# Tail of the factorization-machine kernel re-split into four column blocks, with quarter-row totals and a new interleaving of the closing work on all engines

A Trainium2 kernel in raw Bass, reviewed for correctness before it was run.

## The reference

~~~python
import numpy as np
import jax
import jax.numpy as jnp
def _softmax(x, axis=-1):
    return jax.nn.softmax(x, axis=axis)
def _gelu(x):
    return jax.nn.gelu(x, approximate=True)
def _silu(x):
    return jax.nn.silu(x)
def _sigmoid(x):
    return jax.nn.sigmoid(x)
def _layernorm(x, axis=-1, eps=1e-05):
    m = jnp.mean(x, axis=axis, keepdims=True)
    v = jnp.var(x, axis=axis, keepdims=True)
    return (x - m) / jnp.sqrt(v + eps)
def _scatter_add(tgt, idx, src, axis=0):
    return tgt.at[idx].add(src)
def _segment_sum(src, seg, n):
    return jax.ops.segment_sum(src, seg, n)
kernel_name = 'mk_rec_standalone_d1_rec_r8_199663'
def setup_inputs(seed: int=0):
    np.random.seed(seed)
    _w = jnp.asarray
    def _rec_inputs():
        import jax
        import jax.numpy as jnp
        _rk = jax.random.key(seed)
        r_input_data = jax.random.uniform(jax.random.fold_in(_rk, 1), (1024, 12500), jnp.float32, 0.0, 1)
        return r_input_data
    r_input_data = _rec_inputs()
    def _L0_rec_setup():
        import jax, jax.numpy as jnp
        import numpy as np
        B, N_DIMS, EMBED_DIM = (1024, 12500, 16)
        H1, H2 = (128, 64)
        def _xavier(key, shape):
            fan_in, fan_out = (shape[-1], shape[-2] if len(shape) > 1 else shape[-1])
            lim = jnp.sqrt(6.0 / (fan_in + fan_out)).astype(jnp.float32)
            return jax.random.uniform(key, shape, jnp.float32, -lim, lim)
        key = jax.random.key(seed)
        ks = jax.random.split(key, 9)
        input_data = jax.random.uniform(ks[0], (B, N_DIMS), jnp.float32)
        W_lin = _xavier(ks[1], (1, N_DIMS))
        b_lin = jnp.zeros((1,), jnp.float32)
        factors = _xavier(ks[2], (N_DIMS, EMBED_DIM))
        W1 = _xavier(ks[3], (H1, EMBED_DIM))
        b1 = jnp.zeros((H1,), jnp.float32)
        W2 = _xavier(ks[4], (H2, H1))
        b2 = jnp.zeros((H2,), jnp.float32)
        W3 = _xavier(ks[5], (1, H2))
        b3 = jnp.zeros((1,), jnp.float32)
        return {'input_data': input_data, 'W_lin': W_lin, 'b_lin': b_lin, 'factors': factors, 'W1': W1, 'b1': b1, 'W2': W2, 'b2': b2, 'W3': W3, 'b3': b3}
    _L0_rec_all = _L0_rec_setup()
    _L0_rec_in = {k: v for k, v in _L0_rec_all.items() if k in ('W_lin', 'b_lin', 'factors', 'W1', 'b1', 'W2', 'b2', 'W3', 'b3')}
    del _L0_rec_all
    return {'r_input_data': r_input_data, 'L0_rec_W_lin': _L0_rec_in['W_lin'], 'L0_rec_b_lin': _L0_rec_in['b_lin'], 'L0_rec_factors': _L0_rec_in['factors'], 'L0_rec_W1': _L0_rec_in['W1'], 'L0_rec_b1': _L0_rec_in['b1'], 'L0_rec_W2': _L0_rec_in['W2'], 'L0_rec_b2': _L0_rec_in['b2'], 'L0_rec_W3': _L0_rec_in['W3'], 'L0_rec_b3': _L0_rec_in['b3']}
def reference(r_input_data, L0_rec_W_lin, L0_rec_b_lin, L0_rec_factors, L0_rec_W1, L0_rec_b1, L0_rec_W2, L0_rec_b2, L0_rec_W3, L0_rec_b3):
    import jax
    import jax.numpy as jnp
    def _L0_rec_ref(input_data, W_lin, b_lin, factors, W1, b1, W2, b2, W3, b3):
        import jax, jax.numpy as jnp
        import numpy as np
        B, N_DIMS, EMBED_DIM = (1024, 12500, 16)
        H1, H2 = (128, 64)
        def _xavier(key, shape):
            fan_in, fan_out = (shape[-1], shape[-2] if len(shape) > 1 else shape[-1])
            lim = jnp.sqrt(6.0 / (fan_in + fan_out)).astype(jnp.float32)
            return jax.random.uniform(key, shape, jnp.float32, -lim, lim)
        x_reg = input_data @ W_lin.T + b_lin
        emb = input_data @ factors
        sum_squared = jnp.square(emb.sum(axis=1))
        squared_sum = (jnp.square(input_data) @ jnp.square(factors)).sum(axis=1)
        h = jax.nn.relu(emb @ W1.T + b1)
        h = jax.nn.relu(h @ W2.T + b2)
        dnn_out = h @ W3.T + b3
        x = x_reg + 0.5 * (sum_squared - squared_sum)[:, None] + dnn_out
        x = 0.5 + jax.nn.sigmoid(x) * 5.0
        return x.squeeze()
    y = _L0_rec_ref(r_input_data, L0_rec_W_lin, L0_rec_b_lin, L0_rec_factors, L0_rec_W1, L0_rec_b1, L0_rec_W2, L0_rec_b2, L0_rec_W3, L0_rec_b3)
    return y
_drawn_inputs = setup_inputs
def setup_inputs(seed=0):
    import zlib
    import numpy as np
    out = dict(_drawn_inputs(seed))
    spreads = {'L0_rec_b1': (0.0, 2.0), 'L0_rec_b2': (0.0, 2.0)}
    factors = {'L0_rec_W2': 4.11,
     'r_input_data': 2.809,
     'L0_rec_W_lin': 8.0,
     'L0_rec_factors': 3.77,
     'L0_rec_W1': 4.883}
    for name, (base, spread) in spreads.items():
        noise = np.random.default_rng([zlib.crc32(name.encode()), seed]).standard_normal(out[name].shape)
        drawn = base * np.exp(spread * noise) if base else spread * noise
        out[name] = jnp.asarray(drawn.astype(out[name].dtype))
    for name, factor in factors.items():
        out[name] = (out[name] * factor).astype(out[name].dtype)
    return out
~~~

## The kernel before

This version passed the check below.

~~~python
from contextlib import ExitStack
import concourse.bass as bass
from concourse import mybir
ALU = mybir.AluOpType
ACT = mybir.ActivationFunctionType
AX = mybir.AxisListType
F32 = mybir.dt.float32
BF16 = mybir.dt.bfloat16
B, N, EMB = 1024, 12500, 16
H1, H2 = 128, 64
P = 128
LIN = EMB + 1
WZ = LIN + 1
REST = N % P
HALF = B // 2
CHUNKS = 8
RING = 4
ENDS = 32
ALL = (N - REST) // P
GROUPS = (ALL - 1) // CHUNKS
END_GROUPS = ENDS // CHUNKS
TOTAL = 2 * GROUPS - END_GROUPS
ROUNDS = (GROUPS // RING, (GROUPS - END_GROUPS) // RING)
W_END = ALL - ENDS
assert GROUPS % RING == 0 and (ALL - 1) % CHUNKS == 0 and END_GROUPS == RING
BY_DVE = 3
BY_ACT = (3, 2)
PITCH = CHUNKS * HALF + 64
BLOCKS = ((0, 512), (512, 320), (832, 192))
PIECES = ((1, 0, (2, 2), (2, 2)), (1, 8, (2, 2), (2, 2)), (1, 16, (2, 2), (2, 2)), (1, 24, (2, 2), (2, 2)),
          (2, 0, (2, 2), (2, 2)), (2, 8, (2, 2), (2, 2)), (2, 16, (2, 2), (2, 2)), (2, 24, (2, 2), (2,)),
          (2, 30, (2,), ()))
C_W1 = 0
C_W2 = C_W1 + H1
C_B1 = C_W2 + H2
C_B2 = C_B1 + 1
C_W3 = C_B2 + 1
C_BLIN = C_W3 + 2
C_B3 = C_BLIN + 1
C_SE = C_B3 + 1
C_SX = C_SE + 1
C_HALF = C_SX + 1
C_ALL = C_HALF + 2
HD_P = ALL * LIN
HD_L = HD_P + C_ALL
HD = HD_L + LIN
def fm_kernel(nc, head, x_first, x_rest, x_groups, x_end, out):
    with ExitStack() as ctx:
        def sb(name, shape, dt=F32):
            return ctx.enter_context(nc.sbuf_tensor(name, shape, dt))
        def bank(name):
            return ctx.enter_context(nc.psum_tensor(name, [P, HALF], F32))
        def sem(name):
            return ctx.enter_context(nc.semaphore(name))
        hd = sb("hd", [P, HD])
        xf = sb("xf", [P, B])
        xl = sb("xl", [P, B])
        xr = sb("xr", [P, RING, CHUNKS, HALF])
        sqf = sb("sqf", [P, B])
        sql = sb("sql", [P, B])
        sq = sb("sq", [P, RING, CHUNKS, HALF])
        fsq = sb("fsq", [P, ALL, EMB])
        fsql = sb("fsql", [P, EMB])
        s_all = sb("s_all", [P, ALL])
        wr = sb("wr", [P, RING, CHUNKS, LIN])
        wz = sb("wz", [P, RING, CHUNKS, WZ])
        ws = sb("ws", [P, ENDS + 2, WZ])
        bias = sb("bias", [P, 1])
        zero = sb("zero", [P, HALF], BF16)
        lin = sb("lin", [P, B])
        rest = sb("rest", [P, BLOCKS[2][1]])
        qs = sb("qs", [P, BLOCKS[2][1]])
        h1 = sb("h1", [P, B])
        h2 = sb("h2", [P, HALF])
        gsq = sb("gsq", [P, HALF])
        sg = sb("sg", [P, HALF])
        y = sb("y", [P, HALF])
        warm = sb("warm", [P, 1])
        w = hd[:, 0:HD_P].rearrange("p (c k) -> p c k", k=LIN)
        pr = hd[:, HD_P:HD_L]
        wl = hd[:, HD_L:HD]
        p_lin = [bank("p_lin0"), bank("p_lin1")]
        p_sq = bank("p_sq")
        p_tot = [bank("p_tot0"), bank("p_tot1")]
        p_h1 = [bank("p_h10"), bank("p_h11")]
        p_h2 = bank("p_h2")
        hd_landed = sem("hd_landed")
        first_landed = sem("first_landed")
        rest_landed = sem("rest_landed")
        x_landed = [sem(f"x_landed{s}") for s in range(RING)]
        end_landed = [sem(f"end_landed{i}") for i in range(len(PIECES))]
        y_stored = sem("y_stored")
        zero_set = sem("zero_set")
        pads_set = sem("pads_set")
        fsq_ready = sem("fsq_ready")
        s_ready = sem("s_ready")
        bias_ready = sem("bias_ready")
        ws_ready = sem("ws_ready")
        wr_ready = sem("wr_ready")
        wz_ready = sem("wz_ready")
        first_squared = sem("first_squared")
        rest_squared = sem("rest_squared")
        act_squared = sem("act_squared")
        dve_squared = sem("dve_squared")
        sq_used = sem("sq_used")
        act_end_squared = sem("act_end_squared")
        dve_end_squared = sem("dve_end_squared")
        rest_copied = sem("rest_copied")
        squares_done = sem("squares_done")
        qs_ready = sem("qs_ready")
        nb = range(len(BLOCKS))
        p_lin_done = [sem(f"p_lin_done{k}") for k in nb]
        lin_ready = [sem(f"lin_ready{k}") for k in nb]
        p_h1_done = [sem(f"p_h1_done{k}") for k in nb]
        h1a_ready = [sem(f"h1a_ready{k}") for k in nb]
        h1b_ready = [sem(f"h1b_ready{k}") for k in nb]
        p_h2_done = [sem(f"p_h2_done{k}") for k in nb]
        h2_ready = [sem(f"h2_ready{k}") for k in nb]
        p_es_done = [sem(f"p_es_done{k}") for k in nb]
        gsq_ready = [sem(f"gsq_ready{k}") for k in nb]
        p_tot_done = [sem(f"p_tot_done{k}") for k in nb]
        sg_ready = [sem(f"sg_ready{k}") for k in nb]
        y_ready = [sem(f"y_ready{k}") for k in nb]
        block = ctx.enter_context(nc.Block())
        def half(h):
            return slice(h * HALF, (h + 1) * HALF)
        def cols(k):
            c, n = BLOCKS[k]
            return slice(c, c + n)
        def part(k, u):
            c, n = BLOCKS[k]
            return slice(c + u * n // 2, c + (u + 1) * n // 2)
        def row(k):
            c, n = BLOCKS[k]
            return slice(c // 2, (c + n) // 2)
        def tot_bank(k):
            return p_tot[k % 2]
        def width(i):
            return BLOCKS[PIECES[i][0]][1]
        def piece(a, i, c, n):
            at = ENDS * (BLOCKS[PIECES[i][0]][0] - HALF)
            return a[:, at + c * width(i):at + (c + n) * width(i)]
        xe = xr[:, :].rearrange("p s c b -> p (s c b)")
        sq_end = sq[:, :].rearrange("p s c b -> p (s c b)")
        def chunks(i):
            return sum(PIECES[i][2]) + sum(PIECES[i][3])
        def last_slot(i):
            k, c = PIECES[i][:2]
            return (ENDS * (BLOCKS[k][0] - HALF) + (c + chunks(i)) * BLOCKS[k][1] - 1) // (CHUNKS * HALF)
        def act_count(i, j):
            return sum(len(q[2]) for q in PIECES[:i]) + j + 1
        def dve_count(i, j):
            return sum(len(q[3]) for q in PIECES[:i]) + j + 1
        @block.sync
        def _(sp):
            sp.dma_start(hd[:, :], head).then_inc(hd_landed, 16)
            sp.dma_start(xf[:, :], x_first).then_inc(first_landed, 16)
            sp.dma_start(xl[0:REST, :], x_rest).then_inc(rest_landed, 16)
            for s in range(RING):
                sp.dma_start(xr[:, s].rearrange("p c b -> p (c b)"), x_groups[s, :, 0:CHUNKS * HALF]).then_inc(x_landed[s], 16)
            with sp.Fori(1, sum(ROUNDS)) as r:
                for s in range(RING):
                    sp.wait_ge(sq_used, RING * r + s + 1)
                    sp.dma_start(xr[:, s].rearrange("p c b -> p (c b)"),
                                 x_groups[bass.ds(RING * r + s, 1), :, 0:CHUNKS * HALF].rearrange("g p n -> (g p) n")
                                 ).then_inc(x_landed[s], 16)
            at = 0
            for i in range(len(PIECES)):
                c, n = PIECES[i][1], chunks(i)
                rows = x_end[at:at + P * n * width(i)].rearrange("(p m) -> p m", p=P)
                sp.wait_ge(sq_used, TOTAL + last_slot(i) + 1)
                sp.dma_start(piece(xe, i, c, n), rows).then_inc(end_landed[i], 16)
                at += P * n * width(i)
            for k in range(3):
                sp.wait_ge(y_ready[k], 1)
                sp.dma_start(out[cols(k)].rearrange("(u b) -> u b", u=2), y[64:P:32, row(k)]).then_inc(y_stored, 16)
            sp.wait_ge(y_stored, 48)
        @block.gpsimd
        def _(pool):
            nc.gpsimd.memset(wz[:, :, :, :], 0.0).then_inc(pads_set, 1)
            nc.gpsimd.memset(ws[:, :, :], 0.0).then_inc(pads_set, 1)
            nc.gpsimd.memset(gsq[:, :], 0.0).then_inc(pads_set, 1)
            pool.wait_ge(hd_landed, 16)
            pool.wait_ge(pads_set, 2)
            pool.wait_ge(s_ready, 1)
            nc.gpsimd.tensor_copy(ws[:, 0, LIN:WZ], s_all[:, 0:1]).then_inc(ws_ready, 1)
            nc.gpsimd.tensor_copy(ws[:, 1:ENDS + 1, LIN:WZ].rearrange("p c k -> p (c k)"),
                                  s_all[:, W_END:ALL]).then_inc(ws_ready, 1)
            def place(g, s, at):
                pool.wait_ge(sq_used, g + 1)
                nc.gpsimd.tensor_copy(wr[:, bass.ds(s, 1), :, :].rearrange("p s c k -> p (s c) k"),
                                      w[:, bass.ds(at, CHUNKS), :]).then_inc(wr_ready, 1)
                nc.gpsimd.tensor_copy(wz[:, bass.ds(s, 1), :, LIN:WZ].rearrange("p s c k -> p (s c k)"),
                                      s_all[:, bass.ds(at, CHUNKS)]).then_inc(wz_ready, 1)
            with pool.Fori(0, ROUNDS[0]) as r:
                with pool.Fori(0, RING) as s:
                    place(RING * r + s, s, 1 + CHUNKS * (RING * r + s))
            with pool.Fori(0, ROUNDS[1]) as r:
                with pool.Fori(0, RING) as s:
                    place(GROUPS + RING * r + s, s, 1 + CHUNKS * (RING * r + s))
        @block.scalar
        def _(act):
            act.wait_ge(zero_set, 1)
            nc.scalar.activation(warm[:, :], zero[:, 0:1], ACT.Sigmoid)
            act.wait_ge(first_landed, 16)
            nc.scalar.activation(sqf[:, :], xf[:, :], ACT.Square).then_inc(first_squared, 1)
            def squares(r, s):
                act.wait_ge(x_landed[s], 16 * (r + 1))
                act.wait_ge(sq_used, RING * r + s + 1)
                c = BY_DVE
                for n in BY_ACT:
                    nc.scalar.activation(sq[:, s, c:c + n, :], xr[:, s, c:c + n, :],
                                         ACT.Square).then_inc(act_squared, 1)
                    c += n
            def square_end(i):
                c = PIECES[i][1]
                act.wait_ge(end_landed[i], 16)
                for n in PIECES[i][2]:
                    nc.scalar.activation(piece(sq_end, i, c, n), piece(xe, i, c, n),
                                         ACT.Square).then_inc(act_end_squared, 1)
                    c += n
            def copy_lin(k, u):
                nc.scalar.copy(lin[:, part(k, u)], p_lin[k][:, u * BLOCKS[k][1] // 2:(u + 1) * BLOCKS[k][1] // 2]
                               ).then_inc(lin_ready[k], 1)
            def layer1(k):
                act.wait_ge(p_h1_done[k], 1)
                nc.scalar.activation(h1[:, part(k, 0)], p_h1[0][:, 0:BLOCKS[k][1] // 2], ACT.Relu,
                                     bias=pr[:, C_B1:C_B1 + 1]).then_inc(h1a_ready[k], 1)
            def embedding_square(k):
                act.wait_ge(p_es_done[k], 1)
                nc.scalar.activation(gsq[0:64, row(k)], tot_bank(k)[0:64, row(k)], ACT.Square).then_inc(gsq_ready[k], 1)
            def sigmoid(k):
                act.wait_ge(p_tot_done[k], 1)
                nc.scalar.activation(sg[64:P, row(k)], tot_bank(k)[64:P, row(k)], ACT.Sigmoid,
                                     bias=bias[64:P, :]).then_inc(sg_ready[k], 1)
            with act.Fori(0, ROUNDS[0]) as r:
                for s in range(RING):
                    squares(r, s)
            act.wait_ge(sq_used, RING + GROUPS)
            copy_lin(0, 0)
            copy_lin(0, 1)
            layer1(0)
            act.wait_ge(pads_set, 3)
            embedding_square(0)
            act.wait_ge(bias_ready, 1)
            sigmoid(0)
            with act.Fori(ROUNDS[0], sum(ROUNDS)) as r:
                for s in range(RING):
                    squares(r, s)
            for i in range(4):
                square_end(i)
            square_end(4)
            act.wait_ge(p_lin_done[1], 1)
            copy_lin(1, 0)
            copy_lin(1, 1)
            layer1(1)
            nc.scalar.copy(rest[:, :], p_lin[1][:, BLOCKS[1][1]:HALF]).then_inc(rest_copied, 1)
            square_end(5)
            embedding_square(1)
            square_end(6)
            square_end(7)
            square_end(8)
            sigmoid(1)
            embedding_square(2)
            act.wait_ge(squares_done, 1)
            nc.scalar.copy(qs[:, :], p_sq[:, 0:BLOCKS[2][1]]).then_inc(qs_ready, 1)
            sigmoid(2)
        @block.vector
        def _(dve):
            nc.vector.memset(zero[:, :], 0.0).then_inc(zero_set, 1)
            dve.wait_ge(hd_landed, 16)
            nc.vector.scalar_tensor_tensor(fsq[:, :, :], w[:, :, 0:EMB], -0.5, w[:, :, 0:EMB],
                                           ALU.mult, ALU.mult).then_inc(fsq_ready, 1)
            nc.vector.scalar_tensor_tensor(fsql[0:REST, :], wl[0:REST, 0:EMB], -0.5, wl[0:REST, 0:EMB],
                                           ALU.mult, ALU.mult).then_inc(fsq_ready, 1)
            dve.wait_ge(fsq_ready, 2)
            nc.vector.tensor_reduce(s_all[:, :], fsq[:, :, :], AX.X, ALU.add).then_inc(s_ready, 1)
            dve.wait_ge(pads_set, 2)
            nc.vector.tensor_reduce(ws[0:REST, ENDS + 1, LIN:WZ], fsql[0:REST, :], AX.X, ALU.add).then_inc(s_ready, 1)
            nc.vector.tensor_tensor(bias[:, :], pr[:, C_BLIN:C_BLIN + 1], pr[:, C_B3:C_B3 + 1],
                                    ALU.add).then_inc(bias_ready, 1)
            dve.wait_ge(rest_landed, 16)
            nc.vector.tensor_tensor(sql[0:REST, :], xl[0:REST, :], xl[0:REST, :], ALU.mult).then_inc(rest_squared, 1)
            def squares(r, s):
                dve.wait_ge(x_landed[s], 16 * (r + 1))
                dve.wait_ge(sq_used, RING * r + s + 1)
                nc.vector.tensor_tensor(sq[:, s, 0:BY_DVE, :], xr[:, s, 0:BY_DVE, :], xr[:, s, 0:BY_DVE, :],
                                        ALU.mult).then_inc(dve_squared, 1)
            def square_end(i):
                c = PIECES[i][1] + sum(PIECES[i][2])
                dve.wait_ge(end_landed[i], 16)
                for n in PIECES[i][3]:
                    nc.vector.tensor_tensor(piece(sq_end, i, c, n), piece(xe, i, c, n), piece(xe, i, c, n),
                                            ALU.mult).then_inc(dve_end_squared, 1)
                    c += n
            def copy_block(k):
                dve.wait_ge(p_lin_done[k], 1)
                nc.vector.tensor_tensor(lin[:, cols(k)], p_lin[0][:, 0:BLOCKS[k][1]], rest[:, :],
                                        ALU.add).then_inc(lin_ready[k], 1)
            def layer1(k, bank, n):
                at = BLOCKS[k][0] + BLOCKS[k][1] - n
                nc.vector.tensor_scalar(h1[:, at:at + n], bank[:, 0:n], pr[:, C_B1:C_B1 + 1], 0.0,
                                        ALU.add, ALU.max).then_inc(h1b_ready[k], 1)
            def layer2(k):
                dve.wait_ge(p_h2_done[k], 1)
                nc.vector.tensor_scalar(h2[:, row(k)], p_h2[:, row(k)], pr[:, C_B2:C_B2 + 1], 0.0,
                                        ALU.add, ALU.max).then_inc(h2_ready[k], 1)
            def scale(k):
                dve.wait_ge(sg_ready[k], 1)
                nc.vector.tensor_scalar(y[64:P, row(k)], sg[64:P, row(k)], 5.0, 0.5,
                                        ALU.mult, ALU.add).then_inc(y_ready[k], 1)
            with dve.Fori(0, ROUNDS[0]) as r:
                for s in range(RING):
                    squares(r, s)
            dve.wait_ge(p_h1_done[0], 2)
            layer1(0, p_h1[1], BLOCKS[0][1] // 2)
            layer2(0)
            scale(0)
            with dve.Fori(ROUNDS[0], sum(ROUNDS)) as r:
                for s in range(RING):
                    squares(r, s)
            for i in range(5):
                square_end(i)
            dve.wait_ge(p_h1_done[1], 2)
            layer1(1, p_h1[1], BLOCKS[1][1] // 2)
            square_end(5)
            layer2(1)
            square_end(6)
            square_end(7)
            dve.wait_ge(rest_copied, 1)
            copy_block(2)
            dve.wait_ge(p_h1_done[2], 1)
            layer1(2, p_h1[0], BLOCKS[2][1])
            scale(1)
            layer2(2)
            scale(2)
        @block.tensor
        def _(pe):
            def add_mm(out, lhsT, rhs):
                return nc.tensor.matmul(out, lhsT, rhs, start=False, stop=False, skip_group_check=True)
            def clear(ps):
                return nc.tensor.matmul(ps, zero[:, 0:P], zero[:, 0:ps.shape[1]], start=True, stop=False,
                                        skip_group_check=True)
            pe.wait_ge(zero_set, 1)
            for ps in (*p_lin, p_sq, *p_tot):
                mm = clear(ps[:, :])
            mm.then_inc(sq_used, RING)
            def quad(ps, t, m, c, n):
                return ps[32 * (t % 4):32 * (t % 4) + m, c:c + n]
            pe.wait_ge(hd_landed, 16)
            pe.wait_ge(first_landed, 16)
            for h in range(2):
                add_mm(quad(p_lin[h], 0, LIN, 0, HALF), w[:, 0, :], xf[:, half(h)])
            pe.wait_ge(rest_landed, 16)
            for h in range(2):
                add_mm(quad(p_lin[h], 1, LIN, 0, HALF), wl[0:REST, :], xl[0:REST, half(h)])
            pe.wait_ge(ws_ready, 1)
            pe.wait_ge(first_squared, 1)
            for h in range(2):
                add_mm(quad(p_lin[h], 2, WZ, 0, HALF), ws[:, 0, :], sqf[:, half(h)])
            pe.wait_ge(s_ready, 2)
            pe.wait_ge(rest_squared, 1)
            for h in range(2):
                add_mm(quad(p_lin[h], 3, WZ, 0, HALF), ws[0:REST, ENDS + 1, :], sql[0:REST, half(h)])
            def multiply(r, s, h):
                pe.wait_ge(x_landed[s], 16 * (r + 1))
                pe.wait_ge(wr_ready, RING * r + s + 1)
                for c in range(CHUNKS):
                    add_mm(quad(p_lin[h], c, LIN, 0, HALF), wr[:, s, c, :], xr[:, s, c, :])
            def add_squares(r, s, h):
                g = RING * r + s
                pe.wait_ge(wz_ready, g + 1)
                pe.wait_ge(dve_squared, g + 1)
                pe.wait_ge(act_squared, len(BY_ACT) * g + 1)
                for c in range(BY_DVE + BY_ACT[0]):
                    add_mm(quad(p_lin[h], c, WZ, 0, HALF), wz[:, s, c, :], sq[:, s, c, :])
                pe.wait_ge(act_squared, len(BY_ACT) * g + 2)
                for c in range(BY_DVE + BY_ACT[0], CHUNKS):
                    mm = add_mm(quad(p_lin[h], c, WZ, 0, HALF), wz[:, s, c, :], sq[:, s, c, :])
                mm.then_inc(sq_used, 1)
            def multiply_end(i):
                k, c0 = PIECES[i][:2]
                bank = p_lin[1] if k == 1 else p_lin[0]
                pe.wait_ge(end_landed[i], 16)
                for c in range(c0, c0 + chunks(i)):
                    mm = add_mm(quad(bank, c, LIN, 0, width(i)), w[:, W_END + c, :], piece(xe, i, c, 1))
                return mm
            def add_squares_end(i):
                k, c, by_act, by_dve = PIECES[i]
                bank = p_lin[1] if k == 1 else p_sq
                d = c + sum(by_act)
                def add(c, n):
                    for j in range(c, c + n):
                        mm = add_mm(quad(bank, j, WZ, 0, width(i)), ws[:, 1 + j, :], piece(sq_end, i, j, 1))
                    return mm
                for j in range(len(by_act)):
                    pe.wait_ge(act_end_squared, act_count(i, j))
                    mm = add(c, by_act[j])
                    c += by_act[j]
                    if j < len(by_dve):
                        pe.wait_ge(dve_end_squared, dve_count(i, j))
                        mm = add(d, by_dve[j])
                        d += by_dve[j]
                return mm
            def first_layer(bank, n, rhs):
                for t in range(4):
                    mm = nc.tensor.matmul(bank[32 * t:32 * t + 32, 0:n], pr[:, C_W1 + 32 * t:C_W1 + 32 * t + 32], rhs,
                                          start=True, stop=True, skip_group_check=True)
                return mm
            def layer1(k):
                for u in range(2):
                    pe.wait_ge(lin_ready[k], u + 1)
                    if k:
                        pe.wait_ge((h1a_ready if u == 0 else h1b_ready)[k - 1], 1)
                    first_layer(p_h1[u], BLOCKS[k][1] // 2, lin[:, part(k, u)]).then_inc(p_h1_done[k], 1)
            def terms(k):
                for u in range(2):
                    mm = add_mm(tot_bank(k)[32 * u:32 * u + 1, row(k)], pr[:, C_SE:C_SE + 1], lin[:, part(k, u)])
                mm.then_inc(p_es_done[k], 1)
                for u in range(2):
                    add_mm(tot_bank(k)[64 + 32 * u:65 + 32 * u, row(k)], pr[:, C_SX:C_SX + 1], lin[:, part(k, u)])
            def layer2(k):
                if k:
                    pe.wait_ge(h2_ready[k - 1], 1)
                for t in range(4):
                    mm = nc.tensor.matmul(p_h2[32 * t:32 * t + 32, row(k)],
                                          pr[:, C_W2 + t % 2 * 32:C_W2 + t % 2 * 32 + 32], h1[:, part(k, t // 2)],
                                          start=True, stop=True, skip_group_check=True)
                mm.then_inc(p_h2_done[k], 1)
            def embedding_square(k):
                pe.wait_ge(gsq_ready[k], 1)
                for u in range(2):
                    mm = add_mm(tot_bank(k)[64 + 32 * u:65 + 32 * u, row(k)], pr[:, C_HALF + u:C_HALF + u + 1],
                                gsq[:, row(k)])
                return mm
            def layer3(k):
                pe.wait_ge(h2_ready[k], 1)
                for u in range(2):
                    mm = add_mm(tot_bank(k)[64 + 32 * u:65 + 32 * u, row(k)], pr[:, C_W3 + u:C_W3 + u + 1],
                                h2[:, row(k)])
                return mm
            with pe.Fori(0, ROUNDS[0]) as r:
                for s in range(RING):
                    multiply(r, s, 0)
                    add_squares(r, s, 0)
            layer1(0)
            clear(p_lin[0][:, 0:BLOCKS[2][1]])
            terms(0)
            pe.wait_ge(h1a_ready[0], 1)
            pe.wait_ge(h1b_ready[0], 1)
            layer2(0)
            pe.wait_ge(pads_set, 3)
            embedding_square(0)
            layer3(0).then_inc(p_tot_done[0], 1)
            with pe.Fori(ROUNDS[0], sum(ROUNDS)) as r:
                for s in range(RING):
                    multiply(r, s, 1)
                    add_squares(r, s, 1)
            pe.wait_ge(ws_ready, 2)
            for i in range(3):
                multiply_end(i)
                add_squares_end(i)
            multiply_end(3)
            add_squares_end(3).then_inc(p_lin_done[1], 1)
            multiply_end(4)
            layer1(1)
            add_squares_end(4)
            multiply_end(5)
            terms(1)
            pe.wait_ge(h1a_ready[1], 1)
            pe.wait_ge(h1b_ready[1], 1)
            layer2(1)
            add_squares_end(5)
            multiply_end(6)
            multiply_end(7)
            multiply_end(8).then_inc(p_lin_done[2], 1)
            add_squares_end(6)
            pe.wait_ge(lin_ready[2], 1)
            first_layer(p_h1[0], BLOCKS[2][1], lin[:, cols(2)]).then_inc(p_h1_done[2], 1)
            embedding_square(1)
            layer3(1).then_inc(p_tot_done[1], 1)
            pe.wait_ge(sg_ready[0], 1)
            terms(2)
            pe.wait_ge(h1b_ready[2], 1)
            layer2(2)
            add_squares_end(7)
            add_squares_end(8).then_inc(squares_done, 1)
            embedding_square(2)
            pe.wait_ge(qs_ready, 1)
            n = BLOCKS[2][1] // 2
            for u in range(2):
                add_mm(tot_bank(2)[64 + 32 * u:65 + 32 * u, row(2)], pr[:, C_SX:C_SX + 1], qs[:, u * n:(u + 1) * n])
            layer3(2).then_inc(p_tot_done[2], 1)
def kernel(r_input_data, L0_rec_W_lin, L0_rec_b_lin, L0_rec_factors, L0_rec_W1, L0_rec_b1, L0_rec_W2, L0_rec_b2,
           L0_rec_W3, L0_rec_b3):
    import numpy as np
    import concourse.bacc as bacc
    from concourse.bass_utils import run_bass_kernel_spmd
    f32 = np.float32
    xT = np.asarray(r_input_data).T
    x_first = np.ascontiguousarray(xT[:P])
    x_rest = np.ascontiguousarray(xT[P:P + REST])
    chunks = xT[P + REST:].reshape(ALL - 1, P, B)
    x_groups = np.zeros((TOTAL, P, PITCH), f32)
    for g in range(TOTAL):
        h, c = g // GROUPS, CHUNKS * (g % GROUPS)
        x_groups[g, :, :CHUNKS * HALF] = chunks[c:c + CHUNKS, :, h * HALF:(h + 1) * HALF].transpose(1, 0, 2).reshape(P, -1)
    ends = chunks[ALL - 1 - ENDS:]
    x_end = np.concatenate([ends[c:c + sum(a) + sum(d), :, BLOCKS[k][0]:sum(BLOCKS[k])].transpose(1, 0, 2).ravel()
                            for k, c, a, d in PIECES])
    wrow = np.concatenate([np.asarray(L0_rec_factors), np.asarray(L0_rec_W_lin).T], axis=1)
    head = np.zeros((P, HD), f32)
    head[:, :LIN] = wrow[:P]
    head[:, LIN:HD_P] = wrow[P + REST:].reshape(ALL - 1, P, LIN).transpose(1, 0, 2).reshape(P, -1)
    head[:REST, HD_L:HD] = wrow[P:P + REST]
    params = head[:, HD_P:HD_L]
    for t in range(4):
        params[32 * t:32 * t + EMB, C_W1:C_W1 + H1] = np.asarray(L0_rec_W1).T
        params[32 * t:32 * t + EMB, C_SE] = 1.0
        params[32 * t + EMB:32 * t + EMB + 2, C_SX] = 1.0
    params[:, C_W2:C_W2 + H2] = np.asarray(L0_rec_W2).T
    params[:, C_B1] = np.asarray(L0_rec_b1)
    for u in range(2):
        params[u * H2:(u + 1) * H2, C_B2] = np.asarray(L0_rec_b2)
        params[u * H2:(u + 1) * H2, C_W3 + u] = np.asarray(L0_rec_W3)[0]
        params[32 * u, C_HALF + u] = 0.5
    params[:, C_BLIN] = np.asarray(L0_rec_b_lin)
    params[:, C_B3] = np.asarray(L0_rec_b3)
    arrays = {"head": head, "x_first": x_first, "x_rest": x_rest, "x_groups": x_groups, "x_end": x_end}
    nc = bacc.Bacc("TRN2", target_bir_lowering=False, num_devices=1)
    args = [nc.dram_tensor(f"in_{name}", a.shape, F32, kind="ExternalInput").ap() for name, a in arrays.items()]
    out = nc.dram_tensor("out_y", (B,), F32, kind="ExternalOutput").ap()
    fm_kernel(nc, *args, out)
    r = run_bass_kernel_spmd(nc, [{f"in_{name}": a for name, a in arrays.items()}], core_ids=[0])
    return r.results[0]["out_y"]
~~~

## The change

The change shortens the tail of the kernel by cutting the second half of the batch into three blocks of 256, 160 and 96 columns instead of 320 and 192, so that less work remains after the last load. The totals of each block are spread over four PSUM quadrants (partitions 0, 32, 64 and 96), which halves the free width of the square, sigmoid and scale steps. The embedding sum and the linear term now share one place in the total bank: the sum is written, squared out to `gsq`, and then overwritten by a `start=True` linear matmul. Since ACT now writes every partition of `gsq`, the zero fill of that buffer is dropped, and the end pieces are interleaved with the small layers on ACT, DVE and PE.

~~~diff
--- before.py
+++ after.py
@@ -25,12 +25,14 @@
 assert GROUPS % RING == 0 and (ALL - 1) % CHUNKS == 0 and END_GROUPS == RING
 BY_DVE = 3
 BY_ACT = (3, 2)
 PITCH = CHUNKS * HALF + 64
-BLOCKS = ((0, 512), (512, 320), (832, 192))
-PIECES = ((1, 0, (2, 2), (2, 2)), (1, 8, (2, 2), (2, 2)), (1, 16, (2, 2), (2, 2)), (1, 24, (2, 2), (2, 2)),
-          (2, 0, (2, 2), (2, 2)), (2, 8, (2, 2), (2, 2)), (2, 16, (2, 2), (2, 2)), (2, 24, (2, 2), (2,)),
-          (2, 30, (2,), ()))
+BLOCKS = ((0, 512), (512, 256), (768, 160), (928, 96))
+LAST = len(BLOCKS) - 1
+PIECES = ((1, 0, (4,), (4,)), (1, 8, (4,), (4,)), (1, 16, (4,), (4,)), (1, 24, (4,), (4,)),
+          (2, 0, (4,), (4,)), (2, 8, (4,), (4,)), (2, 16, (4,), (4,)), (2, 24, (4,), (4,)),
+          (3, 0, (2, 2), (2, 2)), (3, 8, (2, 2), (2, 2)), (3, 16, (2, 2), (2, 2)), (3, 24, (2, 1), (2, 1)),
+          (3, 30, (1,), (1,)))
 C_W1 = 0
 C_W2 = C_W1 + H1
 C_B1 = C_W2 + H2
 C_B2 = C_B1 + 1
@@ -39,9 +41,9 @@
 C_B3 = C_BLIN + 1
 C_SE = C_B3 + 1
 C_SX = C_SE + 1
 C_HALF = C_SX + 1
-C_ALL = C_HALF + 2
+C_ALL = C_HALF + 4
 HD_P = ALL * LIN
 HD_L = HD_P + C_ALL
 HD = HD_L + LIN
 def fm_kernel(nc, head, x_first, x_rest, x_groups, x_end, out):
@@ -67,15 +69,15 @@
         ws = sb("ws", [P, ENDS + 2, WZ])
         bias = sb("bias", [P, 1])
         zero = sb("zero", [P, HALF], BF16)
         lin = sb("lin", [P, B])
-        rest = sb("rest", [P, BLOCKS[2][1]])
-        qs = sb("qs", [P, BLOCKS[2][1]])
+        rest = sb("rest", [P, BLOCKS[2][1] + BLOCKS[3][1]])
+        qs = sb("qs", [P, BLOCKS[LAST][1]])
         h1 = sb("h1", [P, B])
         h2 = sb("h2", [P, HALF])
-        gsq = sb("gsq", [P, HALF])
-        sg = sb("sg", [P, HALF])
-        y = sb("y", [P, HALF])
+        gsq = sb("gsq", [P, B // 4])
+        sg = sb("sg", [P, B // 4])
+        y = sb("y", [P, B // 4])
         warm = sb("warm", [P, 1])
         w = hd[:, 0:HD_P].rearrange("p (c k) -> p c k", k=LIN)
         pr = hd[:, HD_P:HD_L]
         wl = hd[:, HD_L:HD]
@@ -132,10 +134,18 @@
             return slice(c + u * n // 2, c + (u + 1) * n // 2)
         def row(k):
             c, n = BLOCKS[k]
             return slice(c // 2, (c + n) // 2)
+        def quarter(k, q):
+            c, n = BLOCKS[k]
+            return slice(c + q * n // 4, c + (q + 1) * n // 4)
+        def line(k):
+            c, n = BLOCKS[k]
+            return slice(c // 4, (c + n) // 4)
         def tot_bank(k):
             return p_tot[k % 2]
+        def end_bank(k):
+            return p_lin[k % 2]
         def width(i):
             return BLOCKS[PIECES[i][0]][1]
         def piece(a, i, c, n):
             at = ENDS * (BLOCKS[PIECES[i][0]][0] - HALF)
@@ -170,17 +180,16 @@
                 rows = x_end[at:at + P * n * width(i)].rearrange("(p m) -> p m", p=P)
                 sp.wait_ge(sq_used, TOTAL + last_slot(i) + 1)
                 sp.dma_start(piece(xe, i, c, n), rows).then_inc(end_landed[i], 16)
                 at += P * n * width(i)
-            for k in range(3):
+            for k in range(len(BLOCKS)):
                 sp.wait_ge(y_ready[k], 1)
-                sp.dma_start(out[cols(k)].rearrange("(u b) -> u b", u=2), y[64:P:32, row(k)]).then_inc(y_stored, 16)
-            sp.wait_ge(y_stored, 48)
+                sp.dma_start(out[cols(k)].rearrange("(q b) -> q b", q=4), y[0:P:32, line(k)]).then_inc(y_stored, 16)
+            sp.wait_ge(y_stored, 16 * len(BLOCKS))
         @block.gpsimd
         def _(pool):
             nc.gpsimd.memset(wz[:, :, :, :], 0.0).then_inc(pads_set, 1)
             nc.gpsimd.memset(ws[:, :, :], 0.0).then_inc(pads_set, 1)
-            nc.gpsimd.memset(gsq[:, :], 0.0).then_inc(pads_set, 1)
             pool.wait_ge(hd_landed, 16)
             pool.wait_ge(pads_set, 2)
             pool.wait_ge(s_ready, 1)
             nc.gpsimd.tensor_copy(ws[:, 0, LIN:WZ], s_all[:, 0:1]).then_inc(ws_ready, 1)
@@ -211,15 +220,15 @@
                 for n in BY_ACT:
                     nc.scalar.activation(sq[:, s, c:c + n, :], xr[:, s, c:c + n, :],
                                          ACT.Square).then_inc(act_squared, 1)
                     c += n
-            def square_end(i):
-                c = PIECES[i][1]
-                act.wait_ge(end_landed[i], 16)
-                for n in PIECES[i][2]:
-                    nc.scalar.activation(piece(sq_end, i, c, n), piece(xe, i, c, n),
-                                         ACT.Square).then_inc(act_end_squared, 1)
-                    c += n
+            def square_end(i, j=0):
+                c = PIECES[i][1] + sum(PIECES[i][2][:j])
+                n = PIECES[i][2][j]
+                if j == 0:
+                    act.wait_ge(end_landed[i], 16)
+                nc.scalar.activation(piece(sq_end, i, c, n), piece(xe, i, c, n),
+                                     ACT.Square).then_inc(act_end_squared, 1)
             def copy_lin(k, u):
                 nc.scalar.copy(lin[:, part(k, u)], p_lin[k][:, u * BLOCKS[k][1] // 2:(u + 1) * BLOCKS[k][1] // 2]
                                ).then_inc(lin_ready[k], 1)
             def layer1(k):
@@ -227,13 +236,13 @@
                 nc.scalar.activation(h1[:, part(k, 0)], p_h1[0][:, 0:BLOCKS[k][1] // 2], ACT.Relu,
                                      bias=pr[:, C_B1:C_B1 + 1]).then_inc(h1a_ready[k], 1)
             def embedding_square(k):
                 act.wait_ge(p_es_done[k], 1)
-                nc.scalar.activation(gsq[0:64, row(k)], tot_bank(k)[0:64, row(k)], ACT.Square).then_inc(gsq_ready[k], 1)
+                nc.scalar.activation(gsq[:, line(k)], tot_bank(k)[:, line(k)], ACT.Square).then_inc(gsq_ready[k], 1)
             def sigmoid(k):
                 act.wait_ge(p_tot_done[k], 1)
-                nc.scalar.activation(sg[64:P, row(k)], tot_bank(k)[64:P, row(k)], ACT.Sigmoid,
-                                     bias=bias[64:P, :]).then_inc(sg_ready[k], 1)
+                nc.scalar.activation(sg[:, line(k)], tot_bank(k)[:, line(k)], ACT.Sigmoid,
+                                     bias=bias[:, :]).then_inc(sg_ready[k], 1)
             with act.Fori(0, ROUNDS[0]) as r:
                 for s in range(RING):
                     squares(r, s)
             act.wait_ge(sq_used, RING + GROUPS)
@@ -246,26 +255,35 @@
             sigmoid(0)
             with act.Fori(ROUNDS[0], sum(ROUNDS)) as r:
                 for s in range(RING):
                     squares(r, s)
-            for i in range(4):
+            for i in range(5):
                 square_end(i)
-            square_end(4)
             act.wait_ge(p_lin_done[1], 1)
             copy_lin(1, 0)
             copy_lin(1, 1)
-            layer1(1)
             nc.scalar.copy(rest[:, :], p_lin[1][:, BLOCKS[1][1]:HALF]).then_inc(rest_copied, 1)
             square_end(5)
+            layer1(1)
             embedding_square(1)
             square_end(6)
             square_end(7)
-            square_end(8)
+            square_end(8, 0)
+            square_end(8, 1)
+            square_end(9, 0)
+            square_end(9, 1)
+            square_end(10, 0)
+            embedding_square(2)
+            square_end(10, 1)
+            square_end(11, 0)
             sigmoid(1)
-            embedding_square(2)
+            square_end(11, 1)
+            square_end(12, 0)
+            embedding_square(3)
+            sigmoid(2)
             act.wait_ge(squares_done, 1)
-            nc.scalar.copy(qs[:, :], p_sq[:, 0:BLOCKS[2][1]]).then_inc(qs_ready, 1)
-            sigmoid(2)
+            nc.scalar.copy(qs[:, :], p_sq[:, 0:BLOCKS[LAST][1]]).then_inc(qs_ready, 1)
+            sigmoid(3)
         @block.vector
         def _(dve):
             nc.vector.memset(zero[:, :], 0.0).then_inc(zero_set, 1)
             dve.wait_ge(hd_landed, 16)
@@ -285,18 +303,20 @@
                 dve.wait_ge(x_landed[s], 16 * (r + 1))
                 dve.wait_ge(sq_used, RING * r + s + 1)
                 nc.vector.tensor_tensor(sq[:, s, 0:BY_DVE, :], xr[:, s, 0:BY_DVE, :], xr[:, s, 0:BY_DVE, :],
                                         ALU.mult).then_inc(dve_squared, 1)
-            def square_end(i):
-                c = PIECES[i][1] + sum(PIECES[i][2])
-                dve.wait_ge(end_landed[i], 16)
-                for n in PIECES[i][3]:
-                    nc.vector.tensor_tensor(piece(sq_end, i, c, n), piece(xe, i, c, n), piece(xe, i, c, n),
-                                            ALU.mult).then_inc(dve_end_squared, 1)
-                    c += n
+            def square_end(i, j=0):
+                c = PIECES[i][1] + sum(PIECES[i][2]) + sum(PIECES[i][3][:j])
+                n = PIECES[i][3][j]
+                if j == 0:
+                    dve.wait_ge(end_landed[i], 16)
+                nc.vector.tensor_tensor(piece(sq_end, i, c, n), piece(xe, i, c, n), piece(xe, i, c, n),
+                                        ALU.mult).then_inc(dve_end_squared, 1)
             def copy_block(k):
                 dve.wait_ge(p_lin_done[k], 1)
-                nc.vector.tensor_tensor(lin[:, cols(k)], p_lin[0][:, 0:BLOCKS[k][1]], rest[:, :],
+                c, n = BLOCKS[k]
+                nc.vector.tensor_tensor(lin[:, cols(k)], end_bank(k)[:, 0:n],
+                                        rest[:, c - BLOCKS[2][0]:c + n - BLOCKS[2][0]],
                                         ALU.add).then_inc(lin_ready[k], 1)
             def layer1(k, bank, n):
                 at = BLOCKS[k][0] + BLOCKS[k][1] - n
                 nc.vector.tensor_scalar(h1[:, at:at + n], bank[:, 0:n], pr[:, C_B1:C_B1 + 1], 0.0,
@@ -306,9 +326,9 @@
                 nc.vector.tensor_scalar(h2[:, row(k)], p_h2[:, row(k)], pr[:, C_B2:C_B2 + 1], 0.0,
                                         ALU.add, ALU.max).then_inc(h2_ready[k], 1)
             def scale(k):
                 dve.wait_ge(sg_ready[k], 1)
-                nc.vector.tensor_scalar(y[64:P, row(k)], sg[64:P, row(k)], 5.0, 0.5,
+                nc.vector.tensor_scalar(y[:, line(k)], sg[:, line(k)], 5.0, 0.5,
                                         ALU.mult, ALU.add).then_inc(y_ready[k], 1)
             with dve.Fori(0, ROUNDS[0]) as r:
                 for s in range(RING):
                     squares(r, s)
@@ -318,23 +338,36 @@
             scale(0)
             with dve.Fori(ROUNDS[0], sum(ROUNDS)) as r:
                 for s in range(RING):
                     squares(r, s)
-            for i in range(5):
+            for i in range(6):
                 square_end(i)
             dve.wait_ge(p_h1_done[1], 2)
             layer1(1, p_h1[1], BLOCKS[1][1] // 2)
-            square_end(5)
+            square_end(6)
             layer2(1)
-            square_end(6)
             square_end(7)
+            square_end(8, 0)
+            square_end(8, 1)
             dve.wait_ge(rest_copied, 1)
             copy_block(2)
+            square_end(9, 0)
+            square_end(9, 1)
             dve.wait_ge(p_h1_done[2], 1)
             layer1(2, p_h1[0], BLOCKS[2][1])
+            square_end(10, 0)
+            square_end(10, 1)
+            square_end(11, 0)
+            square_end(11, 1)
+            copy_block(3)
+            layer2(2)
+            square_end(12, 0)
+            dve.wait_ge(p_h1_done[3], 1)
+            layer1(3, p_h1[1], BLOCKS[3][1])
             scale(1)
-            layer2(2)
             scale(2)
+            layer2(3)
+            scale(3)
         @block.tensor
         def _(pe):
             def add_mm(out, lhsT, rhs):
                 return nc.tensor.matmul(out, lhsT, rhs, start=False, stop=False, skip_group_check=True)
@@ -379,16 +412,16 @@
                     mm = add_mm(quad(p_lin[h], c, WZ, 0, HALF), wz[:, s, c, :], sq[:, s, c, :])
                 mm.then_inc(sq_used, 1)
             def multiply_end(i):
                 k, c0 = PIECES[i][:2]
-                bank = p_lin[1] if k == 1 else p_lin[0]
+                bank = end_bank(k)
                 pe.wait_ge(end_landed[i], 16)
                 for c in range(c0, c0 + chunks(i)):
                     mm = add_mm(quad(bank, c, LIN, 0, width(i)), w[:, W_END + c, :], piece(xe, i, c, 1))
                 return mm
             def add_squares_end(i):
                 k, c, by_act, by_dve = PIECES[i]
-                bank = p_lin[1] if k == 1 else p_sq
+                bank = p_sq if k == LAST else end_bank(k)
                 d = c + sum(by_act)
                 def add(c, n):
                     for j in range(c, c + n):
                         mm = add_mm(quad(bank, j, WZ, 0, width(i)), ws[:, 1 + j, :], piece(sq_end, i, j, 1))
@@ -412,47 +445,50 @@
                     pe.wait_ge(lin_ready[k], u + 1)
                     if k:
                         pe.wait_ge((h1a_ready if u == 0 else h1b_ready)[k - 1], 1)
                     first_layer(p_h1[u], BLOCKS[k][1] // 2, lin[:, part(k, u)]).then_inc(p_h1_done[k], 1)
-            def terms(k):
-                for u in range(2):
-                    mm = add_mm(tot_bank(k)[32 * u:32 * u + 1, row(k)], pr[:, C_SE:C_SE + 1], lin[:, part(k, u)])
+            def embedding_sum(k):
+                for q in range(4):
+                    mm = nc.tensor.matmul(tot_bank(k)[32 * q:32 * q + 1, line(k)], pr[:, C_SE:C_SE + 1],
+                                          lin[:, quarter(k, q)], start=True, stop=False, skip_group_check=True)
                 mm.then_inc(p_es_done[k], 1)
-                for u in range(2):
-                    add_mm(tot_bank(k)[64 + 32 * u:65 + 32 * u, row(k)], pr[:, C_SX:C_SX + 1], lin[:, part(k, u)])
+            def linear(k):
+                pe.wait_ge(gsq_ready[k], 1)
+                for q in range(4):
+                    nc.tensor.matmul(tot_bank(k)[32 * q:32 * q + 1, line(k)], pr[:, C_SX:C_SX + 1],
+                                     lin[:, quarter(k, q)], start=True, stop=False, skip_group_check=True)
+            def embedding_square(k):
+                for q in range(4):
+                    add_mm(tot_bank(k)[32 * q:32 * q + 1, line(k)], pr[:, C_HALF + q:C_HALF + q + 1], gsq[:, line(k)])
             def layer2(k):
                 if k:
                     pe.wait_ge(h2_ready[k - 1], 1)
                 for t in range(4):
                     mm = nc.tensor.matmul(p_h2[32 * t:32 * t + 32, row(k)],
                                           pr[:, C_W2 + t % 2 * 32:C_W2 + t % 2 * 32 + 32], h1[:, part(k, t // 2)],
                                           start=True, stop=True, skip_group_check=True)
                 mm.then_inc(p_h2_done[k], 1)
-            def embedding_square(k):
-                pe.wait_ge(gsq_ready[k], 1)
-                for u in range(2):
-                    mm = add_mm(tot_bank(k)[64 + 32 * u:65 + 32 * u, row(k)], pr[:, C_HALF + u:C_HALF + u + 1],
-                                gsq[:, row(k)])
-                return mm
             def layer3(k):
                 pe.wait_ge(h2_ready[k], 1)
-                for u in range(2):
-                    mm = add_mm(tot_bank(k)[64 + 32 * u:65 + 32 * u, row(k)], pr[:, C_W3 + u:C_W3 + u + 1],
-                                h2[:, row(k)])
-                return mm
+                c, n = BLOCKS[k]
+                for q in range(4):
+                    at = c // 2 + q % 2 * n // 4
+                    mm = add_mm(tot_bank(k)[32 * q:32 * q + 1, line(k)], pr[:, C_W3 + q // 2:C_W3 + q // 2 + 1],
+                                h2[:, at:at + n // 4])
+                mm.then_inc(p_tot_done[k], 1)
             with pe.Fori(0, ROUNDS[0]) as r:
                 for s in range(RING):
                     multiply(r, s, 0)
                     add_squares(r, s, 0)
             layer1(0)
             clear(p_lin[0][:, 0:BLOCKS[2][1]])
-            terms(0)
+            embedding_sum(0)
             pe.wait_ge(h1a_ready[0], 1)
             pe.wait_ge(h1b_ready[0], 1)
             layer2(0)
-            pe.wait_ge(pads_set, 3)
+            linear(0)
             embedding_square(0)
-            layer3(0).then_inc(p_tot_done[0], 1)
+            layer3(0)
             with pe.Fori(ROUNDS[0], sum(ROUNDS)) as r:
                 for s in range(RING):
                     multiply(r, s, 1)
                     add_squares(r, s, 1)
@@ -463,35 +499,56 @@
             multiply_end(3)
             add_squares_end(3).then_inc(p_lin_done[1], 1)
             multiply_end(4)
             layer1(1)
+            multiply_end(5)
+            embedding_sum(1)
             add_squares_end(4)
-            multiply_end(5)
-            terms(1)
+            add_squares_end(5)
+            multiply_end(6)
+            pe.wait_ge(rest_copied, 1)
+            clear(p_lin[1][:, 0:BLOCKS[3][1]])
             pe.wait_ge(h1a_ready[1], 1)
             pe.wait_ge(h1b_ready[1], 1)
             layer2(1)
-            add_squares_end(5)
-            multiply_end(6)
+            linear(1)
+            add_squares_end(6)
             multiply_end(7)
-            multiply_end(8).then_inc(p_lin_done[2], 1)
-            add_squares_end(6)
+            add_squares_end(7).then_inc(p_lin_done[2], 1)
+            multiply_end(8)
+            multiply_end(9)
             pe.wait_ge(lin_ready[2], 1)
             first_layer(p_h1[0], BLOCKS[2][1], lin[:, cols(2)]).then_inc(p_h1_done[2], 1)
+            pe.wait_ge(sg_ready[0], 1)
+            embedding_sum(2)
             embedding_square(1)
-            layer3(1).then_inc(p_tot_done[1], 1)
-            pe.wait_ge(sg_ready[0], 1)
-            terms(2)
+            layer3(1)
+            add_squares_end(8)
+            multiply_end(10)
+            add_squares_end(9)
+            multiply_end(11)
+            multiply_end(12).then_inc(p_lin_done[3], 1)
             pe.wait_ge(h1b_ready[2], 1)
             layer2(2)
-            add_squares_end(7)
-            add_squares_end(8).then_inc(squares_done, 1)
+            linear(2)
             embedding_square(2)
+            add_squares_end(10)
+            pe.wait_ge(lin_ready[3], 1)
+            first_layer(p_h1[1], BLOCKS[3][1], lin[:, cols(3)]).then_inc(p_h1_done[3], 1)
+            pe.wait_ge(sg_ready[1], 1)
+            embedding_sum(3)
+            layer3(2)
+            add_squares_end(11)
+            add_squares_end(12).then_inc(squares_done, 1)
+            pe.wait_ge(h1b_ready[3], 1)
+            layer2(3)
+            linear(3)
+            embedding_square(3)
             pe.wait_ge(qs_ready, 1)
-            n = BLOCKS[2][1] // 2
-            for u in range(2):
-                add_mm(tot_bank(2)[64 + 32 * u:65 + 32 * u, row(2)], pr[:, C_SX:C_SX + 1], qs[:, u * n:(u + 1) * n])
-            layer3(2).then_inc(p_tot_done[2], 1)
+            n = BLOCKS[3][1] // 4
+            for q in range(4):
+                add_mm(tot_bank(3)[32 * q:32 * q + 1, line(3)], pr[:, C_SX:C_SX + 1], qs[:, q * n:(q + 1) * n])
+            layer3(3)
 def kernel(r_input_data, L0_rec_W_lin, L0_rec_b_lin, L0_rec_factors, L0_rec_W1, L0_rec_b1, L0_rec_W2, L0_rec_b2,
            L0_rec_W3, L0_rec_b3):
     import numpy as np
     import concourse.bacc as bacc
@@ -517,14 +574,14 @@
     for t in range(4):
         params[32 * t:32 * t + EMB, C_W1:C_W1 + H1] = np.asarray(L0_rec_W1).T
         params[32 * t:32 * t + EMB, C_SE] = 1.0
         params[32 * t + EMB:32 * t + EMB + 2, C_SX] = 1.0
+        params[32 * t, C_HALF + t] = 0.5
     params[:, C_W2:C_W2 + H2] = np.asarray(L0_rec_W2).T
     params[:, C_B1] = np.asarray(L0_rec_b1)
     for u in range(2):
         params[u * H2:(u + 1) * H2, C_B2] = np.asarray(L0_rec_b2)
         params[u * H2:(u + 1) * H2, C_W3 + u] = np.asarray(L0_rec_W3)[0]
-        params[32 * u, C_HALF + u] = 0.5
     params[:, C_BLIN] = np.asarray(L0_rec_b_lin)
     params[:, C_B3] = np.asarray(L0_rec_b3)
     arrays = {"head": head, "x_first": x_first, "x_rest": x_rest, "x_groups": x_groups, "x_end": x_end}
     nc = bacc.Bacc("TRN2", target_bir_lowering=False, num_devices=1)
~~~

## The check

The check is the build for the chip, then a run in the instruction-level simulator with its race detector on. The run must end, and the outputs must be finite and agree with the reference within bounds. The ways it can end:

A. it passes
B. a data race: two accesses to the same memory (SBUF, PSUM or DRAM) that nothing orders, a PSUM bank conflict among them
C. a semaphore race: a wait that different increments can meet, or an increment or clear that is not ordered with a wait and can change what the wait sees
D. deadlock or hang: instructions wait on each other for ever, whether the build finds the cycle, the simulator stops, or the run times out
E. NaN or inf turns up in an output or on the way
F. wrong values: finite, but they differ from the reference by more than the check allows
G. a read of memory that was never written or still holds another tile's data, or an access out of bounds
H. the build refuses the kernel: no space, an operand or instruction that the hardware rules do not allow, or a check of the builder such as low-precision accumulation
I. the chip stops the program with an error

## The review, before the run

**Counts on `pads_set` (least trusted).** The old Pool stream raised it three times, for `wz`, `ws` and `gsq`. The change deletes `nc.gpsimd.memset(gsq[:, :], 0.0).then_inc(pads_set, 1)`, so the semaphore now ends at 2.

Its waits are these:
- Pool, `pool.wait_ge(pads_set, 2)`: met.
- DVE, `dve.wait_ge(pads_set, 2)`: met.
- PE, `pe.wait_ge(pads_set, 3)`: removed by the diff.
- ACT, `act.wait_ge(pads_set, 3)`, between `layer1(0)` and `embedding_square(0)`: no hunk touches it.

The hunk headers confirm the last item. One ACT hunk ends at old line 239, `act.wait_ge(sq_used, RING + GROUPS)`. The next begins at old line 246, `sigmoid(0)`. The six lines between are the two `copy_lin` calls, `layer1(0)`, this wait, `embedding_square(0)` and the `bias_ready` wait. New numbering (249 to 254) also leaves six, so the wait survives with its value of 3.

Nothing else increments `pads_set`, so ACT stops there after the first half:
- PE issues `embedding_sum(0)` and `layer2(0)`, then blocks in `linear(0)` on `gsq_ready[0]`, which only ACT raises.
- DVE blocks in `scale(0)` on `sg_ready[0]`.
- `sq_used` stays at 4 + 12 = 16, so SP blocks on 17 and Pool blocks in `place` for group 16.

No engine can move.

**Other places, checked in case that wait were met.**

Geometry: blocks start at 0, 512, 768 and 928 and end at 1024. The `piece` offsets are 0, 8192 and 13312, and the last ends at 16384 = RING·CHUNKS·HALF. Each of blocks 1 to 3 has 32 chunks. Safe.

End pieces: `TOTAL + last_slot(i) + 1` runs from 21 to 24, and `sq_used` would end at 24. ACT and DVE issue their squares in piece order, so `act_count` and `dve_count` match. Safe.

`p_lin[1]` reuse for block 3: `layer1(1)` waits for both `lin_ready[1]` increments, and `pe.wait_ge(rest_copied, 1)` precedes the clear. `rest` holds 256 columns, and `copy_block(3)` reads 160 to 256. Safe.

`p_lin[0]` for block 2 is cleared after `lin_ready[0]` reaches 2 and read after `p_lin_done[2]`. Block 3 uses other banks. Safe.

`p_h1`: bank 0 is reused after `h1a_ready[1]` and bank 1 after `h1b_ready[1]`. Safe.

Total banks: `start=True` clears written-bits over the whole bank in the quadrants written, as the Trainium skill's PSUM page says. Blocks 0 and 2 share `p_tot[0]`; blocks 1 and 3 share `p_tot[1]`. `sg_ready[0]` and `sg_ready[1]` are waited for before `embedding_sum(2)` and `embedding_sum(3)`, so no open sum loses its bits. `linear(k)` waits for `gsq_ready[k]`, so ACT's read precedes the overwrite.

Rows other than 32q in the total banks: the first full-bank `clear` wrote zeros, and a later `start=True` clears bits but not data. `gsq` is therefore finite on all 128 partitions, and dropping its memset is sound as data flow.

Index mapping: `layer3` takes `q // 2` for the W3 column and `q % 2 * n // 4` inside the part, which matches `layer2`. `C_HALF` has four columns with 0.5 at row 32t. The store `y[0:P:32, line(k)]` matches `quarter`. Safe.

Block 3 squares accumulate in `p_sq[:, 0:96]`, and `qs` is copied after `squares_done`. Numerics are those of the earlier version.

Build limits: the new PSUM start partitions are 0, 32, 64 and 96. SBUF use shrinks, and about 90 semaphores are used of the 256 on the core, of which some are reserved.

Chances: A 2%, B 2%, C 1%, D 92%, E 0.5%, F 1%, G 0.5%, H 1%, I 0%.

Forecast: D.

## The result

The version deadlocked.

~~~text
DeadlockException: Deadlock detected!
simulate(): machine quiescent with 41 timeline(s) still parked — deadlock:
  core 0 I-1214: parked on SemWait { wait: SyncWait { sync_type: semaphore, id: 133, ant_name: Some("sq_used"), wait_mode: sem_ge_reg, wait_value: None, wait_reg: Some("SP_tmp_66") }, receive_overhead_ns: 0 }
  core 0 I-1223: parked on SemWait { wait: SyncWait { sync_type: semaphore, id: 133, ant_name: Some("sq_used"), wait_mode: sem_ge_reg, wait_value: None, wait_reg: Some("Pool_tmp_211") }, receive_overhead_ns: 8 }
  core 0 I-299: parked on SemWait { wait: SyncWait { sync_type: semaphore, id: 122, ant_name: Some("pads_set"), wait_mode: sem_ge_imm, wait_value: Some(3), wait_reg: None }, receive_overhead_ns: 4 }
  core 0 I-442: parked on SemWait { wait: SyncWait { sync_type: semaphore, id: 179, ant_name: Some("sg_ready0"), wait_mode: sem_ge_imm, wait_value: Some(1), wait_reg: None }, receive_overhead_ns: 7 }
  core 0 I-444: parked on DeviceAcquire { device: Engine { engine: DVE, component: WAIT_STAGE }, role: OTHER, parts: DeviceParts { mask: 65535, mode: 0 } }
  core 0 I-707: parked on DeviceAcquire { device: Engine { engine: PE, component: WAIT_STAGE }, role: OTHER, parts: DeviceParts { mask: 65535, mode: 0 } }
  core 0 I-707: parked on SemWait { wait: SyncWait { sync_type: semaphore, id: 171, ant_name: Some("gsq_ready0"), wait_mode: sem_ge_imm, wait_value: Some(1), wait_reg: None }, receive_overhead_ns: 29 }
  core 0 I-708: parked on DeviceAcquire { device: Engine { engine: PE, component: WAIT_STAGE }, role: OTHER, parts: DeviceParts { mask: 65535, mode: 0 } }
  core 0 I-709: parked on DeviceAcquire { device: Engine { engine: PE, component: WAIT_STAGE }, role: OTHER, parts: DeviceParts { mask: 65535, mode: 0 } }
  core 0 I-710: parked on DeviceAcquire { device: Engine { engine: PE, component: WAIT_STAGE }, role: OTHER, parts: DeviceParts { mask: 65535, mode: 0 } }
  core 0 I-711: parked on DeviceAcquire { device: Engine { engine: PE, component: WAIT_STAGE }, role: OTHER, parts: DeviceParts { mask: 65535, mode: 0 } }
  core 0 I-712: parked on DeviceAcquire { device: Engine { engine: PE, component: WAIT_STAGE }, role: OTHER, parts: DeviceParts { mask: 65535, mode: 0 } }
  core 0 I-713: parked on DeviceAcquire { device: Engine { engine: PE, component: WAIT_STAGE }, role: OTHER, parts: DeviceParts { mask: 65535, mode: 0 } }
  core 0 I-714: parked on DeviceAcquire { device: Engine { engine: PE, component: WAIT_STAGE }, role: OTHER, parts: DeviceParts { mask: 65535, mode: 0 } }
[cut]
~~~

## The repair

A later version passed the same check. Against the failing version:

~~~diff
--- before.py
+++ after.py
@@ -249,7 +249,6 @@
             copy_lin(0, 0)
             copy_lin(0, 1)
             layer1(0)
-            act.wait_ge(pads_set, 3)
             embedding_square(0)
             act.wait_ge(bias_ready, 1)
             sigmoid(0)
~~~

## Why

**The fault.** `pads_set` was raised three times in the version before. Each time it was a Pool memset: of `wz`, of `ws` and of `gsq`. The change deletes the third, `nc.gpsimd.memset(gsq[:, :], 0.0).then_inc(pads_set, 1)`. No other line increments the semaphore, so its final value is now 2.

Two waits asked for 3, both guarding the zero fill of `gsq`. The one on PE, `pe.wait_ge(pads_set, 3)`, was deleted with the memset. The one on ACT, `act.wait_ge(pads_set, 3)`, stayed between `layer1(0)` and `embedding_square(0)`. It lies in unchanged lines that the change does not print. The remaining waits ask for 2 and are met.

**Code order.** Here ALL is 97, GROUPS 12, TOTAL 20 and ROUNDS (3, 2).

- PE: the first loop, `layer1(0)`, a clear of `p_lin[0]`, `embedding_sum(0)`, `layer2(0)`, `linear(0)`, `embedding_square(0)`, `layer3(0)`, then the second loop.
- ACT: the first loop, both `copy_lin` calls, `layer1(0)`, the wait for 3, `embedding_square(0)`, `sigmoid(0)`, then the second loop.
- DVE: the first loop, `layer1(0)`, `layer2(0)`, `scale(0)`, then the second loop.

**Who waits for whom.**

- ACT is parked at I-299 on `pads_set` with `wait_value: Some(3)`. Its holder would be a third increment, and none exists in the program. This is the root; the rest follows from it.
- PE is parked at I-707 on `gsq_ready0`, the wait in `linear(0)`. Only ACT's `embedding_square(0)` raises it, and that stands after ACT's wait.
- DVE is parked at I-442 on `sg_ready0`, the wait in `scale(0)`. Only ACT's `sigmoid(0)` raises it, later still.
- `sq_used` received 4 from the clears and 12 from PE's first loop, which makes 16. PE's second loop, after `linear(0)`, would raise it further.
- SP and Pool are both parked on `sq_used` against a register. The message does not print the value. By count, SP's first unmet wait is `RING * r + s + 1` at r = 4, s = 0, which is 17. Pool's is `g + 1` for group 16, also 17.

Pool's position also shows that it had passed `pool.wait_ge(pads_set, 2)`, so the semaphore had reached 2. The entries with `WAIT_STAGE` are on DVE and PE; one is a second entry for I-707 itself, and the others carry later ids than the instruction parked on a semaphore there.

**The repair.** It deletes the one line `act.wait_ge(pads_set, 3)`. This is a cure and does not merely silence the check. The old wait kept ACT's write to `gsq` behind Pool's memset of the same buffer, and that memset is gone. ACT touches neither `wz` nor `ws`, so it needs nothing else from `pads_set`.

The zero fill itself is no longer needed. In the version before, ACT wrote `gsq[0:64, row(k)]` while the matmul read all 128 partitions. Now ACT writes `gsq[:, line(k)]` on every partition, and PE reads the same columns only after `pe.wait_ge(gsq_ready[k], 1)` in `linear(k)`.

The repair changes no other line, and the repaired version passed. The new blocks, pieces, quarter rows, bank reuse and engine interleaving therefore had no part in the failure. Lowering the wait to 2 should also release ACT, but that is not run.

**Not settled.** The list is cut after 14 of the 41 parked entries. The message prints no semaphore values, so the values 2 and 16 come from counting the code.

## On a chip

The fault would also hang a chip: ACT waits for a third increment that no instruction makes, and every other engine ends up waiting behind it. The Trainium skill's page "Debugging Trainium Hangs" lists an unsatisfiable set of semaphore waits as a cause of kernel hangs and says that an execute which outlives its timeout comes back as `NRT_TIMEOUT` or as status 1204. No chip run is shown.

## The review in hindsight

The review named the cause, the chain and the letter. The deciding step was to list every wait on the semaphore whose increment had been deleted, and to ask of each whether the diff touched it. For the ACT wait no hunk showed the line. The review settled it from the hunk headers: "The six lines between are" was not left as a guess, since old lines 240 to 245 and new lines 249 to 254 both hold six lines. The repair's header, which starts at line 249 with `copy_lin(0, 0)`, confirms that count.

Its predicted stops agree with the tool: ACT on `pads_set`, PE on `gsq_ready[0]`, DVE on `sg_ready[0]`, SP and Pool on `sq_used`. It also judged that "dropping its memset is sound as data flow", which is why deleting the wait is a full repair. The places it closed as safe are borne out by the pass of the version that differs in one line. No real flaw is seen.

## What to carry to other kernels

When a change deletes an instruction that increments a semaphore, recount the semaphore's final value and search every engine's stream for waits on it, including the lines the diff does not show. A buffer that several engines touch may have its guard written once per engine, and deleting one guard does not delete the others. When an engine is parked on a constant that the program's increments cannot reach, start there; the other parked engines may only be waiting behind it.
